# A change to a kernel

A Trainium2 kernel in raw Bass. Each change is traced through the code before it is run; then its result is given, and at the end why.

## The inputs

The reference program's inputs, by name, type and shape:

~~~text
L0_attn_hidden_states: float32 [4, 256, 512]
L0_attn_Wq: float32 [512, 4096]
L0_attn_bq: float32 [4096]
L0_attn_Wk: float32 [512, 4096]
L0_attn_bk: float32 [4096]
L0_attn_Wv: float32 [512, 4096]
L0_attn_bv: float32 [4096]
L0_attn_Wo: float32 [4096, 512]
L0_attn_bo: float32 [512]
L0_attn_gq: float32 [4096]
L0_attn_gk: float32 [4096]
L0_ffn_lora_A: float32 [8, 16, 512]
L0_ffn_lora_B: float32 [8, 512, 16]
L0_ffn_W: float32 [512, 512]
L0_ffn_bias: float32 [512]
L0_ffn_lora_weights: float32 [8]
L0_c: float32 [4, 512]
L0_wmod: float32 [512, 3072]
~~~

## The kernel

This version passes the check below. Parts that the changes do not touch are left out, as marked.

~~~python
import concourse.bass as bass
from concourse import mybir
from concourse.alu_op_type import AluOpType as ALU
from contextlib import ExitStack
F32 = mybir.dt.float32
F32R = mybir.dt.float32r
ACT = mybir.ActivationFunctionType
AX = mybir.AxisListType
B, S, D = 4, 256, 512
H, HD = 32, 128
INNER = H * HD
T = B * S
P = 128
KT = D // P
NT = T // P
QT = S // P
HALF = T // 2
NG = H // 2
UNITS = 2 * B
NU = NG * UNITS
LN_EPS, RMS_EPS = 1e-5, 1e-6
SOFTMAX_SCALE = HD ** -0.5
NR, RANK = 8, 16
LORA_SCALE = 2.0
PARTS = ((0, 0), (0, 1), (1, 0))
SA, CA, GA, SB, CB, GB = range(6)
def after(eng, sem, n):
    if isinstance(n, int) and n <= 0:
        return
    eng.wait_ge(sem, n)
def loop_peeled(eng, n, body):
    body(0)
    with eng.Fori(1, n - 1) as i:
        body(i)
    body(n - 1)
def adaln_block(nc, x, wq, bq, wk, bk, wv, bv, wo, bo, gq, gk, lora_a, lora_b, w_ffn, b_ffn,
                lora_w, c, wmod, out):
    ctx = ExitStack()
    with ctx:
        def sb(name, shape, dt=F32):
            return ctx.enter_context(nc.sbuf_tensor(name, shape, dt))
        def sem(name):
            return ctx.enter_context(nc.semaphore(name))
        qk_dram = nc.dram_tensor("qk_spill", [H, 2, P, T], F32, kind="Internal").ap()
        gate_dram = nc.dram_tensor("gate_rows", [2, B, D], F32, kind="Internal").ap()
        hT = [sb("hT_hi", [P, KT, T], F32R), sb("hT_lo", [P, KT, T], F32R)]
        attn = sb("attn", [P, NT, D])
# ... lines 48 to 67 left out
        mod2 = sb("mod2", [P, 2, KT, B])
        stats = sb("stats", [P, NT, 6])
        mv = sb("mv", [P, NT, 2])
        norm = sb("norm", [P, 4, NT])
# ... lines 72 to 84 left out
        x_sb = qk_raw[:, :, :, :].rearrange("p j w t -> p (j w t)").rearrange("p (n d) -> p n d", n=NT)
        wmod_a = attn[:, :, :].rearrange("p n d -> p (n d)").rearrange("p (k m) -> p k m", k=KT)
        wmod_b = wstage[:, :].rearrange("p (k m) -> p k m", k=KT)
# ... lines 88 to 95 left out
        gates = wstage[:, :].rearrange("p (g b d) -> p g b d", g=2, b=B)
        bias_bc = wo_raw[:, 0, :]
# ... lines 98 to 100 left out
        bank = [ctx.enter_context(nc.psum_tensor(f"bank{i}", [P, 512], F32)) for i in range(8)]
# ... lines 102 to 104 left out
        aux_bank = [bank[6], bank[7]]
        x_in = [sem(f"x_in{i}") for i in range(NT // 2)]
        small_in, mod_in = sem("small_in"), sem("mod_in")
# ... lines 108 to 113 left out
        mod_mm, mod_ready = sem("mod_mm"), sem("mod_ready")
# ... lines 115 to 123 left out
        wv_hi, wv_lo, wo_hi, wo_lo = sem("wv_hi_done"), sem("wv_lo_done"), sem("wo_hi_done"), sem("wo_lo_done")
# ... lines 125 to 130 left out
        v_mm, v_hi, v_lo = sem("v_mm"), sem("v_hi_done"), sem("v_lo_done")
        wo_mm, attn_added = sem("wo_mm"), sem("attn_added")
        ffn_in, ffn_mm, ffn_hi, ffn_lo = sem("ffn_in"), sem("ffn_mm"), sem("ffn_hi"), sem("ffn_lo")
        gate_stored, gate_in, bias_in, x_again = sem("gate_stored"), sem("gate_in"), sem("bias_in"), sem("x_again")
        gate_ready, gate_w_in = sem("gate_ready"), sem("gate_w_in")
        var2, root2, xn2, h2_mm, h2_affine, h2_hi, h2_lo = (
            sem("var2"), sem("root2"), sem("xn2"), sem("h2_mm"), sem("h2_affine"), sem("h2_hi"), sem("h2_lo"))
        hl_mm, hl_hi, hl_lo = sem("hl_mm"), sem("hl_hi"), sem("hl_lo")
        bias_gated, x_biased, out_mm, out_gated, out_ready, stored = (
            sem("bias_gated"), sem("x_biased"), sem("out_mm"), sem("out_gated"), sem("out_ready"), sem("stored"))
        x_tiles = x.rearrange("b (q p) d -> p (b q) d", p=P)
        out_tiles = out.rearrange("b (q p) d -> p (b q) d", p=P)
        wmod_t = wmod.rearrange("(k p) m -> p k m", p=P)
# ... lines 144 to 146 left out
        def at(ap, i):
            if isinstance(i, int):
                return ap[i]
            return ap[bass.ds(i, 1)].rearrange("o ... -> (o ...)") if len(ap.shape) == 1 else drop(ap[bass.ds(i, 1)])
        def drop(ap):
            names = "abcdefg"[:len(ap.shape) - 1]
            return ap.rearrange(f"o {' '.join(names)} -> (o {names[0]}) {' '.join(names[1:])}")
        block = ctx.enter_context(nc.Block())
        @block.sync
        def _(sp):
            for t in range(0, NT, 2):
                sp.dma_start(x_sb[:, t:t + 2, :], x_tiles[:, t:t + 2, :]).then_inc(x_in[t // 2], 16)
            def load_w(h, j):
                for w in range(2):
                    sp.dma_start(w_raw[:, j, w], at(w_t[w], h)).then_inc(w_in[j], 16)
            for j in range(2):
                load_w(j, j)
            def pair_a(g):
                for j in range(2):
                    h = 2 * g + j
                    if not (isinstance(g, int) and g == NG - 1):
                        after(sp, w_lo, 2 * h + 2)
                        load_w(h + 2, j)
                    for w in range(2):
                        after(sp, scaled, 4 * h + 2 * w + 2)
                        sp.dma_start(at(qk_dram, h)[w], qk_raw[:, j, w, :]).then_inc(spilled[j], 16)
            loop_peeled(sp, NG, pair_a)
            after(sp, w_lo, 2 * H)
            sp.dma_start(wmod_b[:, :, :], wmod_t[:, :, SB * D:(CB + 1) * D]).then_inc(mod_in, 16)
            def load_qk(g, j):
                for w in range(2):
                    sp.dma_start(qk_raw[:, j, w, :], at(qk_dram, 2 * g + j)[w]).then_inc(qk_in[j], 16)
            for j in range(2):
                after(sp, spilled[j], 32 * NG)
            for j in range(2):
                load_qk(0, j)
            after(sp, rms_mm, 1)
            sp.dma_start(attn[:, :, :], bo.rearrange("(a b d) -> a b d", a=1, b=1).to_broadcast([P, NT, D])).then_inc(bo_in, 16)
            def pair_b(g):
                last = isinstance(g, int) and g == NG - 1
                if not last:
                    for j in range(2):
                        after(sp, qk_lo, 2 * (2 * g + j) + 2)
                        load_qk(g + 1, j)
            loop_peeled(sp, NG, pair_b)
            after(sp, qk_lo, 2 * (H - 1))
            sp.dma_start(ffn_raw, w_ffn.rearrange("(o p) d -> p o d", p=P)).then_inc(ffn_in, 16)
            after(sp, qk_lo, 2 * H)
            sp.dma_start(lora_a_raw, lora_a.rearrange("n r d -> (n r) d")).then_inc(ffn_in, 16)
            for n in range(NR):
                sp.dma_start(lora_b_raw.rearrange("p (o n r) -> p o n r", n=NR, r=RANK)[:, :, n, :],
                             lora_b[n].rearrange("(o p) r -> p o r", p=P)).then_inc(ffn_in, 16)
            after(sp, wo_lo, NG)
            sp.dma_start(bias_bc, b_ffn.rearrange("(a d) -> a d", a=1).to_broadcast([P, D])).then_inc(bias_in, 16)
            after(sp, ffn_mm, 6)
            for t in range(0, NT, 2):
                sp.dma_start(x_sb[:, t:t + 2, :], x_tiles[:, t:t + 2, :]).then_inc(x_again, 16)
            after(sp, gate_ready, 2)
            sp.dma_start(gate_dram.rearrange("g b d -> b g d"), gate_row[:, :, :]).then_inc(gate_stored, 16)
            sp.wait_ge(gate_stored, 16)
            for g in range(2):
                sp.dma_start(gates[:, g], gate_dram[g].rearrange("(a b) d -> a b d", a=1).to_broadcast([P, B, D])).then_inc(gate_in, 16)
            for t in range(NT):
                after(sp, out_ready, t + 1)
                sp.dma_start(out_tiles[:, t, :], attn[:, t, :]).then_inc(stored, 16)
            sp.wait_ge(stored, 16 * NT)
        @block.gpsimd
        def _(pool):
            nc.gpsimd.memset(ones[:], 1.0).then_inc(ones_ready, 1)
            nc.gpsimd.memset(ident[:], 0.0).then_inc(ident_ready, 1)
            pool.wait_ge(ident_ready, 1)
            nc.gpsimd.affine_select(out=ident[:], in_=ident[:], compare_op=ALU.not_equal, fill=1.0, base=0,
                                    pattern=[[-1, P]], channel_multiplier=1).then_inc(ident_ready, 1)
# ... lines 220 to 231 left out
            def split_lo(dst, raw, hi, done):
                nc.gpsimd.tensor_tensor(dst, raw, hi.bitcast(F32), ALU.subtract).then_inc(done, 1)
            def norm_k(g, j):
                after(pool, qk_in[j], 32 * (g + 1))
                nc.gpsimd.tensor_tensor(qk_raw[:, j, 1, :], qk_raw[:, j, 1, :], rk[:, :], ALU.mult).then_inc(k_normed, 1)
            def lo_qk(g, j):
                for w in range(2):
                    after(pool, qk_hi, 2 * (2 * g + j) + w + 1)
                    split_lo(qks[1][:, j, w, :], qk_raw[:, j, w, :], qks[0][:, j, w, :], qk_lo)
            def lo_wv(g):
                after(pool, wv_hi, g + 1)
                split_lo(wvs[1][:, :, :], wv_raw[:, :, :], wvs[0][:, :, :], wv_lo)
            def lo_wo(g):
                after(pool, wo_hi, g + 1)
                split_lo(wos[1][:, :, :], wo_raw[:, :, :], wos[0][:, :, :], wo_lo)
# ... lines 247 to 252 left out
            def pair_b(g):
                last = isinstance(g, int) and g == NG - 1
                if not last:
                    after(pool, wv_lo, g + 1)
                    pool.dma_start(wv_raw[:, :, :], at(wv_t, g + 1)).then_inc(wv_in, 16)
                    norm_k(g + 1, 0)
                    lo_wv(g + 1)
                    lo_qk(g + 1, 0)
                lo_wo(g)
                if not last:
                    after(pool, wo_lo, g + 1)
                    pool.dma_start(wo_raw[:, :, :], at(wo_t, g + 1)).then_inc(wo_in, 16)
                    norm_k(g + 1, 1)
                    lo_qk(g + 1, 1)
                else:
                    after(pool, mod_ready, 4)
                    for i, m in enumerate((GA, GB)):
                        pool.dma_start(wmod_b[:, :, i * D:(i + 1) * D], wmod_t[:, :, m * D:(m + 1) * D]).then_inc(gate_w_in, 16)
            loop_peeled(pool, NG, pair_b)
            pool.wait_ge(gate_in, 32)
            pool.wait_ge(bias_in, 16)
            for b in range(B):
                after(pool, x_biased, 2 * b - 2)
                nc.gpsimd.tensor_tensor(gb_bias[:, b % 2], gates[:, 1, b], bias_bc, ALU.mult).then_inc(bias_gated, 1)
                pool.wait_ge(bias_gated, b + 1)
                for t in (2 * b, 2 * b + 1):
                    pool.wait_ge(xn2, t + 1)
                    nc.gpsimd.tensor_tensor(x_sb[:, t], x_sb[:, t], gb_bias[:, b % 2], ALU.add).then_inc(x_biased, 1)
        @block.scalar
        def _(act):
# ... lines 283 to 314 left out
            def hi_copy(dst, src, done):
                nc.scalar.activation(dst, src, ACT.Copy).then_inc(done, 1)
            def hi_wv(g):
                after(act, wv_in, 16 * (g + 1))
                after(act, v_mm, 8 * g)
                hi_copy(wvs[0][:, :, :], wv_raw[:, :, :], wv_hi)
            def hi_wo(g):
                after(act, wo_in, 16 * (g + 1))
                after(act, wo_mm, 8 * g)
                hi_copy(wos[0][:, :, :], wo_raw[:, :, :], wo_hi)
# ... lines 325 to 334 left out
            def hi_v(n, s):
                after(act, v_mm, n + 1)
                hi_copy(v[0][:, s, :], aux_bank[s % 2][:, 0:2 * HD], v_hi)
# ... lines 338 to 346 left out
            def hi_pT(u, i):
                after(act, pT_mm, u + 1)
                after(act, o_mm, u - 1)
                hi_copy(pT[0][:, i % 2, :, :], pT_bank[i % 2][:, :].rearrange("p (k q) -> p k q", k=QT), pT_hi)
            def hi_o(u, i, h):
                j, b = divmod(i, B)
                after(act, o_mm, u + 1)
                if b == 0:
                    after(act, vec_now_b, h + 1)
                nc.scalar.activation(oT[0][:, j, b * S:(b + 1) * S], o_bank[i % 2][:, 0:S], ACT.Identity,
                                     bias=vec_now[:, j, 4:5]).then_inc(o_hi, 1)
            hi_wv(0)
            loop_peeled(act, NG, pair_a)
            for s in range(2):
                hi_v(s, s)
            act.wait_ge(rms_var, 1)
            nc.scalar.activation(rms[:, 1, :], rms[:, 0, :], ACT.Sqrt).then_inc(rms_root, 1)
            hi_qk(0, 0, 0)
            for s in range(2, 4):
# ... lines 366 to 375 left out
            def pair_b(g):
                first, last = isinstance(g, int) and g == 0, isinstance(g, int) and g == NG - 1
                for i in range(UNITS):
                    u = UNITS * g + i
                    if not (last and i + 1 >= UNITS):
                        hi_pT(u + 1, (i + 1) % UNITS)
                    if i == 0 and not last:
                        hi_wv(g + 1)
                    if i in (1, 2) and not last:
                        hi_qk(g + 1, 0, i - 1)
                    if i == 4:
                        hi_wo(g)
                    if i in (5, 6) and not last:
                        hi_qk(g + 1, 1, i - 5)
                    if not (last and i + 3 >= UNITS):
                        exp(g, u + 3, (i + 3) % UNITS)
                    hi_o(u, i, 2 * g + i // B)
                    if i >= B and not last:
                        for t in range(2):
                            s = 2 * (i - B) + t
                            hi_v(8 * (g + 1) + s, s)
                    if i >= B and last:
                        for n in (2 * (i - B), 2 * (i - B) + 1):
                            hi_ffn(n)
            def hi_ffn(n):
                if n >= 6:
                    return
                act.wait_ge(ffn_mm, n + 1)
                ps = aux_bank[n % 2]
                if n < 4:
                    hi_copy(ffnT[0][:, n, :], ps[:, :], ffn_hi)
                elif n == 4:
                    hi_copy(aT[0], ps[:, :], ffn_hi)
                else:
                    act.wait_ge(dve_step, 1)
                    nc.scalar.activation(bT[0], ps[:, :], ACT.Copy, scale=lora_coef[:, 1:2]).then_inc(ffn_hi, 1)
            loop_peeled(act, NG, pair_b)
            def root(b):
                act.wait_ge(var2, b + 1)
                nc.scalar.activation(norm[:, 1, 2 * b:2 * b + 2], norm[:, 0, 2 * b:2 * b + 2], ACT.Sqrt).then_inc(root2, 1)
            def affine(b):
                for half in range(2):
                    n = 2 * b + half
                    act.wait_ge(h2_mm, n + 1)
                    after(act, h2_lo, n - 1)
                    for i in range(2):
                        k = 2 * half + i
                        nc.scalar.activation(h2_tmp[:, n % 2, i * S:(i + 1) * S], bank[half][:, i * S:(i + 1) * S],
                                             ACT.Identity, scale=mod2[:, 1, k, b:b + 1],
                                             bias=mod2[:, 0, k, b:b + 1]).then_inc(h2_affine, 1)
                    act.wait_ge(h2_affine, 2 * n + 2)
                    nc.scalar.activation(hT[0][:, 2 * half:2 * half + 2, b * S:(b + 1) * S],
                                         h2_tmp[:, n % 2, :].rearrange("p (k t) -> p k t", k=2), ACT.Copy).then_inc(h2_hi, 1)
            def hi_hl(b):
                act.wait_ge(hl_mm, b + 1)
                hi_copy(hlT[0][:, b * S:(b + 1) * S], bank[2 + b % 2][:, 0:S], hl_hi)
            for b in range(B + 2):
                if b < B:
                    root(b)
                if 1 <= b <= B:
                    affine(b - 1)
                if b >= 2:
                    hi_hl(b - 2)
        @block.vector
        def _(dve):
            steps = [0]
            def link(ins):
                steps[0] += 1
                ins.then_inc(dve_step, 1)
                dve.wait_ge(dve_step, steps[0])
            def newton(y, var, tmp):
                link(nc.vector.tensor_tensor(tmp, y, y, ALU.mult))
                link(nc.vector.tensor_tensor(tmp, tmp, var, ALU.mult))
                link(nc.vector.tensor_scalar(tmp, tmp, -0.5, 1.5, ALU.mult, ALU.add))
                return nc.vector.tensor_tensor(y, y, tmp, ALU.mult)
# ... lines 451 to 474 left out
            def modulation(dst, ps, n):
                cols = ps[:, 0:2 * KT * B].rearrange("p (m k b) -> p m k b", m=2, k=KT)
                dve.wait_ge(mod_mm, n + 1)
                nc.vector.tensor_copy(dst[:, 0], cols[:, 0]).then_inc(mod_ready, 1)
                nc.vector.tensor_scalar(dst[:, 1], cols[:, 1], 1.0, None, ALU.add).then_inc(mod_ready, 1)
# ... lines 480 to 489 left out
            def take_vectors(h, j, done):
                src = vec[:, :, h:h + 1] if isinstance(h, int) else vec[:, :, bass.ds(h, 1)]
                nc.vector.tensor_scalar(vec_now[:, j, :], src.rearrange("p a o -> p (a o)"), 1.0, None, ALU.mult).then_inc(done, 1)
# ... lines 493 to 523 left out
            def lo_v(n, s):
                after(dve, v_hi, n + 1)
                nc.vector.tensor_tensor(v[1][:, s, :], aux_bank[s % 2][:, 0:2 * HD], v[0][:, s, :].bitcast(F32),
                                        ALU.subtract).then_inc(v_lo, 1)
# ... lines 528 to 547 left out
            def maxima(u, i):
                b = i % B
                after(dve, score_mm, u + 1)
                nc.vector.tensor_reduce(rowmax[:, i % 2, :], s_bank[i % 2][:, :].rearrange("p (q s) -> p q s", q=QT),
                                        AX.X, ALU.max).then_inc(max_done, 1)
                after(dve, max_done, u + 1)
                nc.vector.tensor_tensor(negmax[:, i % 2, :], rowmax[:, i % 2, :], qscale[:, 1, QT * b:QT * (b + 1)],
                                        ALU.mult).then_inc(negmax_done, 1)
            def normalise(u, i):
                after(dve, exp_done, QT * (u + 1))
                nc.vector.reciprocal(rowinv[:, i % 2, :], rowsum[:, i % 2, :]).then_inc(inv_done, 1)
                after(dve, inv_done, u + 1)
                for q in range(QT):
                    last = nc.vector.tensor_scalar(prob[:, i % 2, q, :], prob[:, i % 2, q, :], rowinv[:, i % 2, q:q + 1],
                                                   None, ALU.mult)
                last.then_inc(prob_ready, 1)
            def lo_pT(u, i):
                after(dve, pT_hi, u + 1)
                nc.vector.tensor_tensor(pT[1][:, i % 2, :, :], pT_bank[i % 2][:, :].rearrange("p (k q) -> p k q", k=QT),
                                        pT[0][:, i % 2, :, :].bitcast(F32), ALU.subtract).then_inc(pT_lo, 1)
            def lo_o(u, i, h):
                j, b = divmod(i, B)
                after(dve, o_hi, u + 1)
                after(dve, vec_now_b, h + 1)
                nc.vector.scalar_tensor_tensor(out=oT[1][:, j, b * S:(b + 1) * S], in0=o_bank[i % 2][:, 0:S],
                                               scalar=vec_now[:, j, 4:5], in1=oT[0][:, j, b * S:(b + 1) * S].bitcast(F32),
                                               op0=ALU.add, op1=ALU.subtract).then_inc(o_lo, 1)
            def add_attn(g, t):
                after(dve, wo_mm, 8 * g + t + 1)
                nc.vector.tensor_tensor(attn[:, t, :], aux_bank[t % 2][:, :], attn[:, t, :], ALU.add).then_inc(attn_added, 1)
            maxima(0, 0)
            maxima(1, 1)
            modulation(mod2, bank[3], 1)
            normalise(0, 0)
            normalise(1, 1)
            lo_pT(0, 0)
# ... lines 584 to 586 left out
            def pair_b(g):
                first, last = isinstance(g, int) and g == 0, isinstance(g, int) and g == NG - 1
                for i in range(UNITS):
                    u = UNITS * g + i
                    if not (last and i + 1 >= UNITS):
                        lo_pT(u + 1, (i + 1) % UNITS)
                    if not (last and i + 3 >= UNITS):
                        maxima(u + 3, (i + 3) % UNITS)
                    if i < B and not first:
                        for t in (2 * i, 2 * i + 1):
                            add_attn(g - 1, t)
                    if not (last and i + 3 >= UNITS):
                        normalise(u + 3, (i + 3) % UNITS)
                    if i % B == 0:
                        after(dve, o_hi, UNITS * (g - 1) + i + B)
                        take_vectors(2 * g + i // B, i // B, vec_now_b)
                    lo_o(u, i, 2 * g + i // B)
                    if i >= B and not last:
                        for s in (2 * (i - B), 2 * (i - B) + 1):
                            lo_v(8 * (g + 1) + s, s)
                    if i >= B and last:
                        for n in (2 * (i - B), 2 * (i - B) + 1):
                            lo_ffn(n)
            def lo_ffn(n):
                ps = aux_bank[n % 2]
                if n < 6:
                    dve.wait_ge(ffn_hi, n + 1)
                if n < 4:
                    nc.vector.tensor_tensor(ffnT[1][:, n, :], ps[:, :], ffnT[0][:, n, :].bitcast(F32), ALU.subtract).then_inc(ffn_lo, 1)
                elif n == 4:
                    nc.vector.tensor_tensor(aT[1], ps[:, :], aT[0].bitcast(F32), ALU.subtract).then_inc(ffn_lo, 1)
                elif n == 5:
                    nc.vector.scalar_tensor_tensor(out=bT[1], in0=ps[:, :], scalar=lora_coef[:, 1:2], in1=bT[0].bitcast(F32),
                                                   op0=ALU.mult, op1=ALU.subtract).then_inc(ffn_lo, 1)
                else:
                    m = n - 6
                    dve.wait_ge(ffn_mm, n + 1)
                    link(nc.vector.tensor_copy(gate_row[:, m, :], ps[0:B, :]))
                    link(nc.vector.tensor_scalar(gate_sign[:, m, :], gate_row[:, m, :], 0.0, 2.0, ALU.is_ge, ALU.mult))
                    link(nc.vector.tensor_scalar(gate_sign[:, m, :], gate_sign[:, m, :], 1.0, None, ALU.subtract))
                    link(nc.vector.tensor_tensor(gate_row[:, m, :], gate_row[:, m, :], gate_sign[:, m, :], ALU.mult))
                    nc.vector.scalar_tensor_tensor(out=gate_row[:, m, :], in0=gate_row[:, m, :], scalar=0.25,
                                                   in1=gate_sign[:, m, :], op0=ALU.max, op1=ALU.mult).then_inc(gate_ready, 1)
            loop_peeled(dve, NG, pair_b)
            def residual(b):
                for t in (2 * b, 2 * b + 1):
                    add_attn(NG - 1, t)
                    dve.wait_ge(attn_added, 8 * (NG - 1) + t + 1)
                    link(nc.vector.tensor_tensor(attn[:, t, :], attn[:, t, :], gates[:, 0, b, :], ALU.mult))
                    link(nc.vector.tensor_tensor(x_sb[:, t, :], attn[:, t, :], x_sb[:, t, :], ALU.add))
                    link(nc.vector.bn_stats(stats[:, t, :], x_sb[:, t, :]))
                    link(nc.vector.bn_aggr(mv[:, t, :], stats[:, t, :]))
                nc.vector.tensor_scalar(norm[:, 0, 2 * b:2 * b + 2], mv[:, 2 * b:2 * b + 2, 1], LN_EPS, None, ALU.add).then_inc(var2, 1)
            def normed(b):
                two = slice(2 * b, 2 * b + 2)
                dve.wait_ge(root2, b + 1)
                link(nc.vector.reciprocal(norm[:, 2, two], norm[:, 1, two]))
                link(newton(norm[:, 2, two], norm[:, 0, two], norm[:, 3, two]))
                for t in (2 * b, 2 * b + 1):
                    nc.vector.tensor_scalar(attn[:, t, :], x_sb[:, t, :], mv[:, t, 0:1], norm[:, 2, t:t + 1],
                                            ALU.subtract, ALU.mult).then_inc(xn2, 1)
            def lo_h2(b):
                for half in range(2):
                    n = 2 * b + half
                    dve.wait_ge(h2_hi, n + 1)
                    part = (slice(None), slice(2 * half, 2 * half + 2), slice(b * S, (b + 1) * S))
                    nc.vector.tensor_tensor(hT[1][part], h2_tmp[:, n % 2, :].rearrange("p (k t) -> p k t", k=2),
                                            hT[0][part].bitcast(F32), ALU.subtract).then_inc(h2_lo, 1)
            def lo_hl(b):
                dve.wait_ge(hl_hi, b + 1)
                nc.vector.tensor_tensor(hlT[1][:, b * S:(b + 1) * S], bank[2 + b % 2][:, 0:S],
                                        hlT[0][:, b * S:(b + 1) * S].bitcast(F32), ALU.subtract).then_inc(hl_lo, 1)
            def finish(b):
                for t in (2 * b, 2 * b + 1):
                    dve.wait_ge(out_mm, t + 1)
                    nc.vector.tensor_tensor(attn[:, t, :], bank[4 + t % 2][:, :], gates[:, 1, b, :], ALU.mult).then_inc(out_gated, 1)
                    dve.wait_ge(out_gated, t + 1)
                    dve.wait_ge(x_biased, t + 1)
                    nc.vector.tensor_tensor(attn[:, t, :], attn[:, t, :], x_sb[:, t, :], ALU.add).then_inc(out_ready, 1)
            dve.wait_ge(gate_in, 32)
            dve.wait_ge(x_again, 16 * (NT // 2))
            for b in range(B + 3):
                if b < B:
                    residual(b)
                if b >= 1 and b - 1 < B:
                    lo_h2(b - 1)
                if b < B:
                    normed(b)
                if b >= 2 and b - 2 < B:
                    lo_hl(b - 2)
                if b >= 3:
                    finish(b - 3)
        @block.tensor
        def _(pe):
            mm = nc.tensor.matmul
            def product(out_, lhs, rhs, steps):
                n = len(steps) * len(PARTS)
                for i, (k, (a, b)) in enumerate([(k, p) for k in steps for p in PARTS]):
                    last = mm(out_, lhs(a, k), rhs(b, k), start=i == 0, stop=i == n - 1)
                return last
# ... lines 687 to 691 left out
            for i in range(5):
                last = nc.tensor.transpose(bank[2][:, i * H:(i + 1) * H], vec_rows[:, i, :], ident[0:H, 0:H])
            last.then_inc(vec_mm, 1)
            def mod_columns(ps, w):
                for m in range(2 * KT):
                    for k in range(KT):
                        last = mm(ps[:, m * B:(m + 1) * B], w[:, k, m * P:(m + 1) * P], cT[:, k, :],
                                  start=k == 0, stop=k == KT - 1)
                return last
            def x_transposes(n):
                half, k = divmod(n, KT)
                pe.wait_ge(xn_ready, 4 * half + 4)
                for t in range(4):
                    last = nc.tensor.transpose(bank[n][:, t * P:(t + 1) * P], x_sb[:, 4 * half + t, k * P:(k + 1) * P], ident[:])
                last.then_inc(hT_mm, 1)
# ... lines 707 to 732 left out
            def values(g, s):
                n = 8 * g + s
                after(pe, wv_lo, g + 1)
                if s < 2 and isinstance(g, int) and g == 0:
                    pe.wait_ge(scaled, 4 * H)
                elif s >= 2 or (isinstance(g, int) and g == 1):
                    after(pe, v_lo, n - 1)
                else:
                    after(pe, attn_added, 8 * (g - 2) + 6 + s + 1)
                product(aux_bank[s % 2][:, 0:2 * HD], lambda a, k: hT[a][:, k, s * P:(s + 1) * P],
                        lambda b, k: wvs[b][:, k, :], range(KT)).then_inc(v_mm, 1)
# ... lines 744 to 758 left out
            def scores(g, u, i):
                j, b = divmod(i, B)
                if b == 0:
                    after(pe, qk_lo, 2 * (2 * g + j) + 2)
                for q in range(QT):
                    rows = slice(b * S + q * P, b * S + (q + 1) * P)
                    last = product(s_bank[i % 2][:, q * S:(q + 1) * S], lambda a, _: qks[a][:, j, 0, rows],
                                   lambda a, _: qks[a][:, j, 1, b * S:(b + 1) * S], [0])
                last.then_inc(score_mm, 1)
            def transposes(u, i):
                after(pe, prob_ready, u + 1)
                after(pe, pT_lo, u - 1)
                for k in range(QT):
                    for q in range(QT):
                        last = nc.tensor.transpose(pT_bank[i % 2][:, k * S + q * P:k * S + (q + 1) * P],
                                                   prob[:, i % 2, q, k * P:(k + 1) * P], ident[:])
                last.then_inc(pT_mm, 1)
            def weigh(g, u, i):
                j, b = divmod(i, B)
                after(pe, pT_lo, u + 1)
                after(pe, v_lo, 8 * g + 2 * b + 2)
                after(pe, o_lo, u - 1)
                product(o_bank[i % 2][:, 0:S], lambda a, k: v[a][:, 2 * b + k, j * HD:(j + 1) * HD],
                        lambda a, k: pT[a][:, i % 2, k, :], range(QT)).then_inc(o_mm, 1)
            def project(g, t):
                after(pe, wo_lo, g + 1)
                after(pe, o_lo, 8 * g + B + t // 2 + 1)
                if t >= 2:
                    after(pe, attn_added, 8 * g + t - 1)
                elif isinstance(g, int) and g == NG - 1:
                    pe.wait_ge(gate_ready, 2)
                else:
                    after(pe, v_lo, 8 * (g + 1) + 6 + t + 1)
                product(aux_bank[t % 2][:, :], lambda a, j: oT[a][:, j, t * P:(t + 1) * P],
                        lambda a, j: wos[a][:, j, :], range(2)).then_inc(wo_mm, 1)
            def ffn_weights(n):
                ps = aux_bank[n % 2]
                if n == 0:
                    pe.wait_ge(ffn_in, 16 * (2 + NR))
                if n < 2:
                    pe.wait_ge(attn_added, 8 * (NG - 2) + 6 + n + 1)
                elif n < 6:
                    pe.wait_ge(ffn_lo, n - 1)
                else:
                    pe.wait_ge(ffn_lo, n - 1)
                    pe.wait_ge(gate_w_in, 32)
                if n < 6:
                    for i in range(KT):
                        src = (ffn_raw[:, i, n * P:(n + 1) * P] if n < 4 else
                               (lora_a_raw if n == 4 else lora_b_raw)[:, i * P:(i + 1) * P])
                        last = nc.tensor.transpose(ps[:, i * P:(i + 1) * P], src, ident[:])
                else:
                    for k in range(KT):
                        last = mm(ps[0:B, :], cT[:, k, :], wmod_b[:, k, (n - 6) * D:(n - 5) * D],
                                  start=k == 0, stop=k == KT - 1)
                last.then_inc(ffn_mm, 1)
            pe.wait_ge(rk_ready, 2)
            scores(0, 0, 0)
            scores(0, 1, 1)
            pe.wait_ge(mod_in, 32)
            mod_columns(bank[3], wmod_b).then_inc(mod_mm, 1)
            transposes(0, 0)
            scores(0, 2, 2)
            def pair_b(g):
                first, last = isinstance(g, int) and g == 0, isinstance(g, int) and g == NG - 1
                for i in range(UNITS):
                    u = UNITS * g + i
                    if not (last and i + 1 >= UNITS):
                        transposes(u + 1, (i + 1) % UNITS)
                    if not (last and i + 3 >= UNITS):
                        scores(g + (i + 3) // UNITS, u + 3, (i + 3) % UNITS)
                    if i < B and not first:
                        for t in (2 * i, 2 * i + 1):
                            project(g - 1, t)
                    weigh(g, u, i)
                    if i >= B and not last:
                        for s in (2 * (i - B), 2 * (i - B) + 1):
                            values(g + 1, s)
                    if i >= B and last:
                        for n in (2 * (i - B), 2 * (i - B) + 1):
                            ffn_weights(n)
            loop_peeled(pe, NG, pair_b)
            for t in range(2):
                project(NG - 1, t)
            def h2_transposes(b):
                pe.wait_ge(xn2, 2 * b + 2)
                for half in range(2):
                    n = 2 * b + half
                    after(pe, h2_affine, 2 * (n - 2) + 2)
                    for i in range(2):
                        for q in range(QT):
                            k = 2 * half + i
                            last = nc.tensor.transpose(bank[half][:, i * S + q * P:i * S + (q + 1) * P],
                                                       attn[:, 2 * b + q, k * P:(k + 1) * P], ident[:])
                    last.then_inc(h2_mm, 1)
            def lora_down(b):
                pe.wait_ge(h2_lo, 2 * b + 2)
                after(pe, hl_lo, b - 1)
                product(bank[2 + b % 2][:, 0:S], lambda a, k: aT[a][:, k * P:(k + 1) * P],
                        lambda a, k: hT[a][:, k, b * S:(b + 1) * S], range(KT)).then_inc(hl_mm, 1)
            def ffn(b):
                for t in (2 * b, 2 * b + 1):
                    ps = bank[4 + t % 2]
                    after(pe, out_gated, t - 1)
                    rows = slice(t * P, (t + 1) * P)
                    for k in range(KT):
                        for a, c_ in PARTS:
                            mm(ps[:, :], hT[a][:, k, rows], ffnT[c_][:, k, :], start=k == 0 and a == c_, stop=False)
                    pe.wait_ge(hl_lo, b + 1)
                    for i, (a, c_) in enumerate(PARTS):
                        last = mm(ps[:, :], hlT[a][:, rows], bT[c_], start=False, stop=i == len(PARTS) - 1)
                    last.then_inc(out_mm, 1)
            for b in range(B + 2):
                if b + 1 < B:
                    for t in (2 * b + 2, 2 * b + 3):
                        project(NG - 1, t)
                if b < B:
                    h2_transposes(b)
                if 1 <= b <= B:
                    lora_down(b - 1)
                if b >= 2:
                    ffn(b - 2)
_INS = ["L0_attn_hidden_states", "L0_attn_Wq", "L0_attn_bq", "L0_attn_Wk", "L0_attn_bk", "L0_attn_Wv", "L0_attn_bv",
        "L0_attn_Wo", "L0_attn_bo", "L0_attn_gq", "L0_attn_gk", "L0_ffn_lora_A", "L0_ffn_lora_B", "L0_ffn_W",
        "L0_ffn_bias", "L0_ffn_lora_weights", "L0_c", "L0_wmod"]
def kernel(**inputs):
# ... lines 885 to 889 left out
    for name in _INS:
        a = np.ascontiguousarray(inputs[name])
        arrays[f"in_{name}"] = a
        args.append(nc.dram_tensor(f"in_{name}", a.shape, mybir.dt.from_np(a.dtype), kind="ExternalInput").ap())
    args.append(nc.dram_tensor("out_x", (B, S, D), F32, kind="ExternalOutput").ap())
# ... lines 895 to 898 left out
~~~

## The check

Each version is built for the chip and then run in the instruction-level simulator with its race detector on. The run must end, and the outputs must be finite and agree with the reference within bounds. A version can fail by a data race, a semaphore race, a deadlock, NaN or inf, wrong values, a read of memory that it has not written, or a refusal by the build. The simulator fills memory that was never written with NaN and refuses most reads of bytes that still belong to an earlier tile.

## Change 1, to the kernel above

~~~diff
--- before.py
+++ after.py
@@ -24,6 +24,7 @@
 LORA_SCALE = 2.0
 PARTS = ((0, 0), (0, 1), (1, 0))
 SA, CA, GA, SB, CB, GB = range(6)
+LAST_PAIR = {0: (6, 7), 1: (0, 1), 2: (2, 3), 3: (4, 5)}
 def after(eng, sem, n):
     if isinstance(n, int) and n <= 0:
         return
@@ -131,8 +132,11 @@
         v_mm, v_hi, v_lo = sem("v_mm"), sem("v_hi_done"), sem("v_lo_done")
         wo_mm, attn_added = sem("wo_mm"), sem("attn_added")
         ffn_in, ffn_mm, ffn_hi, ffn_lo = sem("ffn_in"), sem("ffn_mm"), sem("ffn_hi"), sem("ffn_lo")
-        gate_stored, gate_in, bias_in, x_again = sem("gate_stored"), sem("gate_in"), sem("bias_in"), sem("x_again")
+        gate_stored, gate_in, bias_in, x_again = (
+            sem("gate_stored"), sem("gate_in"), sem("bias_in"), [sem(f"x_again{i}") for i in range(B)])
+        gate_mm = sem("gate_mm")
         gate_ready, gate_w_in = sem("gate_ready"), sem("gate_w_in")
+        attn_gated, x_under, last_gated, x_done = sem("attn_gated"), sem("x_under"), sem("last_gated"), sem("x_done")
         var2, root2, xn2, h2_mm, h2_affine, h2_hi, h2_lo = (
             sem("var2"), sem("root2"), sem("xn2"), sem("h2_mm"), sem("h2_affine"), sem("h2_hi"), sem("h2_lo"))
         hl_mm, hl_hi, hl_lo = sem("hl_mm"), sem("hl_hi"), sem("hl_lo")
@@ -188,6 +192,10 @@
                     for j in range(2):
                         after(sp, qk_lo, 2 * (2 * g + j) + 2)
                         load_qk(g + 1, j)
+                if isinstance(g, int) and g == 0:
+                    after(sp, mod_ready, 4)
+                    for i, m in enumerate((GA, GB)):
+                        sp.dma_start(wmod_b[:, :, i * D:(i + 1) * D], wmod_t[:, :, m * D:(m + 1) * D]).then_inc(gate_w_in, 16)
             loop_peeled(sp, NG, pair_b)
             after(sp, qk_lo, 2 * (H - 1))
             sp.dma_start(ffn_raw, w_ffn.rearrange("(o p) d -> p o d", p=P)).then_inc(ffn_in, 16)
@@ -196,16 +204,16 @@
             for n in range(NR):
                 sp.dma_start(lora_b_raw.rearrange("p (o n r) -> p o n r", n=NR, r=RANK)[:, :, n, :],
                              lora_b[n].rearrange("(o p) r -> p o r", p=P)).then_inc(ffn_in, 16)
-            after(sp, wo_lo, NG)
-            sp.dma_start(bias_bc, b_ffn.rearrange("(a d) -> a d", a=1).to_broadcast([P, D])).then_inc(bias_in, 16)
-            after(sp, ffn_mm, 6)
-            for t in range(0, NT, 2):
-                sp.dma_start(x_sb[:, t:t + 2, :], x_tiles[:, t:t + 2, :]).then_inc(x_again, 16)
             after(sp, gate_ready, 2)
             sp.dma_start(gate_dram.rearrange("g b d -> b g d"), gate_row[:, :, :]).then_inc(gate_stored, 16)
             sp.wait_ge(gate_stored, 16)
             for g in range(2):
                 sp.dma_start(gates[:, g], gate_dram[g].rearrange("(a b) d -> a b d", a=1).to_broadcast([P, B, D])).then_inc(gate_in, 16)
+            after(sp, ffn_mm, 6)
+            for t in range(0, NT, 2):
+                sp.dma_start(x_sb[:, t:t + 2, :], x_tiles[:, t:t + 2, :]).then_inc(x_again[t // 2], 16)
+            after(sp, wo_lo, NG)
+            sp.dma_start(bias_bc, b_ffn.rearrange("(a d) -> a d", a=1).to_broadcast([P, D])).then_inc(bias_in, 16)
             for t in range(NT):
                 after(sp, out_ready, t + 1)
                 sp.dma_start(out_tiles[:, t, :], attn[:, t, :]).then_inc(stored, 16)
@@ -264,12 +272,14 @@
                     pool.dma_start(wo_raw[:, :, :], at(wo_t, g + 1)).then_inc(wo_in, 16)
                     norm_k(g + 1, 1)
                     lo_qk(g + 1, 1)
-                else:
-                    after(pool, mod_ready, 4)
-                    for i, m in enumerate((GA, GB)):
-                        pool.dma_start(wmod_b[:, :, i * D:(i + 1) * D], wmod_t[:, :, m * D:(m + 1) * D]).then_inc(gate_w_in, 16)
             loop_peeled(pool, NG, pair_b)
             pool.wait_ge(gate_in, 32)
+            for t in range(NT):
+                pool.wait_ge(attn_added, 8 * (NG - 2) + t + 1)
+                pool.wait_ge(x_again[t // 2], 16)
+                nc.gpsimd.tensor_tensor(attn[:, t], attn[:, t], gates[:, 0, t // QT], ALU.mult).then_inc(attn_gated, 1)
+                pool.wait_ge(attn_gated, t + 1)
+                nc.gpsimd.tensor_tensor(attn[:, t], attn[:, t], x_sb[:, t], ALU.add).then_inc(x_under, 1)
             pool.wait_ge(bias_in, 16)
             for b in range(B):
                 after(pool, x_biased, 2 * b - 2)
@@ -355,6 +365,9 @@
                     after(act, vec_now_b, h + 1)
                 nc.scalar.activation(oT[0][:, j, b * S:(b + 1) * S], o_bank[i % 2][:, 0:S], ACT.Identity,
                                      bias=vec_now[:, j, 4:5]).then_inc(o_hi, 1)
+            def root(b):
+                act.wait_ge(var2, b + 1)
+                nc.scalar.activation(norm[:, 1, 2 * b:2 * b + 2], norm[:, 0, 2 * b:2 * b + 2], ACT.Sqrt).then_inc(root2, 1)
             hi_wv(0)
             loop_peeled(act, NG, pair_a)
             for s in range(2):
@@ -394,9 +407,11 @@
                         for t in range(2):
                             s = 2 * (i - B) + t
                             hi_v(8 * (g + 1) + s, s)
-                    if i >= B and last:
-                        for n in (2 * (i - B), 2 * (i - B) + 1):
+                    if last:
+                        for n in LAST_PAIR.get(i, ()):
                             hi_ffn(n)
+                        if i > B + 1:
+                            root(i - B - 2)
             def hi_ffn(n):
                 if n >= 6:
                     return
@@ -410,9 +425,6 @@
                     act.wait_ge(dve_step, 1)
                     nc.scalar.activation(bT[0], ps[:, :], ACT.Copy, scale=lora_coef[:, 1:2]).then_inc(ffn_hi, 1)
             loop_peeled(act, NG, pair_b)
-            def root(b):
-                act.wait_ge(var2, b + 1)
-                nc.scalar.activation(norm[:, 1, 2 * b:2 * b + 2], norm[:, 0, 2 * b:2 * b + 2], ACT.Sqrt).then_inc(root2, 1)
             def affine(b):
                 for half in range(2):
                     n = 2 * b + half
@@ -429,13 +441,12 @@
             def hi_hl(b):
                 act.wait_ge(hl_mm, b + 1)
                 hi_copy(hlT[0][:, b * S:(b + 1) * S], bank[2 + b % 2][:, 0:S], hl_hi)
-            for b in range(B + 2):
-                if b < B:
-                    root(b)
-                if 1 <= b <= B:
-                    affine(b - 1)
-                if b >= 2:
-                    hi_hl(b - 2)
+            root(B - 1)
+            affine(0)
+            for b in range(B):
+                if b + 1 < B:
+                    affine(b + 1)
+                hi_hl(b)
         @block.vector
         def _(dve):
             steps = [0]
@@ -575,9 +586,28 @@
             def add_attn(g, t):
                 after(dve, wo_mm, 8 * g + t + 1)
                 nc.vector.tensor_tensor(attn[:, t, :], aux_bank[t % 2][:, :], attn[:, t, :], ALU.add).then_inc(attn_added, 1)
+            def residual(b):
+                for t in (2 * b, 2 * b + 1):
+                    dve.wait_ge(wo_mm, 8 * (NG - 1) + t + 1)
+                    dve.wait_ge(x_under, t + 1)
+                    nc.vector.tensor_tensor(x_sb[:, t, :], aux_bank[t % 2][:, :], gates[:, 0, b, :], ALU.mult).then_inc(last_gated, 1)
+                    dve.wait_ge(last_gated, t + 1)
+                    nc.vector.tensor_tensor(x_sb[:, t, :], x_sb[:, t, :], attn[:, t, :], ALU.add).then_inc(x_done, 1)
+                    dve.wait_ge(x_done, t + 1)
+                    link(nc.vector.bn_stats(stats[:, t, :], x_sb[:, t, :]))
+                    last = nc.vector.bn_aggr(mv[:, t, :], stats[:, t, :])
+                link(last)
+                nc.vector.tensor_scalar(norm[:, 0, 2 * b:2 * b + 2], mv[:, 2 * b:2 * b + 2, 1], LN_EPS, None, ALU.add).then_inc(var2, 1)
+            def normed(b):
+                two = slice(2 * b, 2 * b + 2)
+                dve.wait_ge(root2, b + 1)
+                link(nc.vector.reciprocal(norm[:, 2, two], norm[:, 1, two]))
+                link(newton(norm[:, 2, two], norm[:, 0, two], norm[:, 3, two]))
+                for t in (2 * b, 2 * b + 1):
+                    nc.vector.tensor_scalar(attn[:, t, :], x_sb[:, t, :], mv[:, t, 0:1], norm[:, 2, t:t + 1],
+                                            ALU.subtract, ALU.mult).then_inc(xn2, 1)
             maxima(0, 0)
             maxima(1, 1)
-            modulation(mod2, bank[3], 1)
             normalise(0, 0)
             normalise(1, 1)
             lo_pT(0, 0)
@@ -604,9 +634,15 @@
                     if i >= B and not last:
                         for s in (2 * (i - B), 2 * (i - B) + 1):
                             lo_v(8 * (g + 1) + s, s)
-                    if i >= B and last:
-                        for n in (2 * (i - B), 2 * (i - B) + 1):
+                    if first and i == B - 1:
+                        modulation(mod2, aux_bank[0], 1)
+                    if last:
+                        for n in LAST_PAIR.get(i, ()):
                             lo_ffn(n)
+                        if i > B:
+                            residual(i - B - 1)
+                        if i == UNITS - 1:
+                            normed(0)
             def lo_ffn(n):
                 ps = aux_bank[n % 2]
                 if n < 6:
@@ -620,7 +656,7 @@
                                                    op0=ALU.mult, op1=ALU.subtract).then_inc(ffn_lo, 1)
                 else:
                     m = n - 6
-                    dve.wait_ge(ffn_mm, n + 1)
+                    dve.wait_ge(gate_mm, m + 1)
                     link(nc.vector.tensor_copy(gate_row[:, m, :], ps[0:B, :]))
                     link(nc.vector.tensor_scalar(gate_sign[:, m, :], gate_row[:, m, :], 0.0, 2.0, ALU.is_ge, ALU.mult))
                     link(nc.vector.tensor_scalar(gate_sign[:, m, :], gate_sign[:, m, :], 1.0, None, ALU.subtract))
@@ -628,23 +664,6 @@
                     nc.vector.scalar_tensor_tensor(out=gate_row[:, m, :], in0=gate_row[:, m, :], scalar=0.25,
                                                    in1=gate_sign[:, m, :], op0=ALU.max, op1=ALU.mult).then_inc(gate_ready, 1)
             loop_peeled(dve, NG, pair_b)
-            def residual(b):
-                for t in (2 * b, 2 * b + 1):
-                    add_attn(NG - 1, t)
-                    dve.wait_ge(attn_added, 8 * (NG - 1) + t + 1)
-                    link(nc.vector.tensor_tensor(attn[:, t, :], attn[:, t, :], gates[:, 0, b, :], ALU.mult))
-                    link(nc.vector.tensor_tensor(x_sb[:, t, :], attn[:, t, :], x_sb[:, t, :], ALU.add))
-                    link(nc.vector.bn_stats(stats[:, t, :], x_sb[:, t, :]))
-                    link(nc.vector.bn_aggr(mv[:, t, :], stats[:, t, :]))
-                nc.vector.tensor_scalar(norm[:, 0, 2 * b:2 * b + 2], mv[:, 2 * b:2 * b + 2, 1], LN_EPS, None, ALU.add).then_inc(var2, 1)
-            def normed(b):
-                two = slice(2 * b, 2 * b + 2)
-                dve.wait_ge(root2, b + 1)
-                link(nc.vector.reciprocal(norm[:, 2, two], norm[:, 1, two]))
-                link(newton(norm[:, 2, two], norm[:, 0, two], norm[:, 3, two]))
-                for t in (2 * b, 2 * b + 1):
-                    nc.vector.tensor_scalar(attn[:, t, :], x_sb[:, t, :], mv[:, t, 0:1], norm[:, 2, t:t + 1],
-                                            ALU.subtract, ALU.mult).then_inc(xn2, 1)
             def lo_h2(b):
                 for half in range(2):
                     n = 2 * b + half
@@ -663,19 +682,15 @@
                     dve.wait_ge(out_gated, t + 1)
                     dve.wait_ge(x_biased, t + 1)
                     nc.vector.tensor_tensor(attn[:, t, :], attn[:, t, :], x_sb[:, t, :], ALU.add).then_inc(out_ready, 1)
-            dve.wait_ge(gate_in, 32)
-            dve.wait_ge(x_again, 16 * (NT // 2))
-            for b in range(B + 3):
+            residual(B - 1)
+            for b in range(B + 1):
+                if b + 1 < B:
+                    normed(b + 1)
                 if b < B:
-                    residual(b)
-                if b >= 1 and b - 1 < B:
-                    lo_h2(b - 1)
-                if b < B:
-                    normed(b)
-                if b >= 2 and b - 2 < B:
-                    lo_hl(b - 2)
-                if b >= 3:
-                    finish(b - 3)
+                    lo_h2(b)
+                    lo_hl(b)
+                if b >= 1:
+                    finish(b - 1)
         @block.tensor
         def _(pe):
             mm = nc.tensor.matmul
@@ -692,8 +707,8 @@
             for i in range(5):
                 last = nc.tensor.transpose(bank[2][:, i * H:(i + 1) * H], vec_rows[:, i, :], ident[0:H, 0:H])
             last.then_inc(vec_mm, 1)
-            def mod_columns(ps, w):
-                for m in range(2 * KT):
+            def mod_columns(ps, w, tiles=range(2 * KT)):
+                for m in tiles:
                     for k in range(KT):
                         last = mm(ps[:, m * B:(m + 1) * B], w[:, k, m * P:(m + 1) * P], cT[:, k, :],
                                   start=k == 0, stop=k == KT - 1)
@@ -733,6 +748,8 @@
             def values(g, s):
                 n = 8 * g + s
                 after(pe, wv_lo, g + 1)
+                if s == 0 and isinstance(g, int) and g == 1:
+                    pe.wait_ge(mod_ready, 4)
                 if s < 2 and isinstance(g, int) and g == 0:
                     pe.wait_ge(scaled, 4 * H)
                 elif s >= 2 or (isinstance(g, int) and g == 1):
@@ -783,10 +800,18 @@
             def project(g, t):
                 after(pe, wo_lo, g + 1)
                 after(pe, o_lo, 8 * g + B + t // 2 + 1)
-                if t >= 2:
+                if isinstance(g, int) and g == NG - 1:
+                    if t < 2:
+                        pe.wait_ge(ffn_lo, 4 + t + 1)
+                    else:
+                        pe.wait_ge(last_gated, t - 1)
+                elif isinstance(g, int) and g == NG - 2 and t >= 2:
+                    if t < 4:
+                        pe.wait_ge(gate_ready, t - 1)
+                    else:
+                        pe.wait_ge(ffn_lo, t - 3)
+                elif t >= 2:
                     after(pe, attn_added, 8 * g + t - 1)
-                elif isinstance(g, int) and g == NG - 1:
-                    pe.wait_ge(gate_ready, 2)
                 else:
                     after(pe, v_lo, 8 * (g + 1) + 6 + t + 1)
                 product(aux_bank[t % 2][:, :], lambda a, j: oT[a][:, j, t * P:(t + 1) * P],
@@ -795,13 +820,9 @@
                 ps = aux_bank[n % 2]
                 if n == 0:
                     pe.wait_ge(ffn_in, 16 * (2 + NR))
-                if n < 2:
-                    pe.wait_ge(attn_added, 8 * (NG - 2) + 6 + n + 1)
-                elif n < 6:
-                    pe.wait_ge(ffn_lo, n - 1)
-                else:
-                    pe.wait_ge(ffn_lo, n - 1)
+                if n == 6:
                     pe.wait_ge(gate_w_in, 32)
+                pe.wait_ge(attn_added, 8 * (NG - 2) + (n - 6 if n >= 6 else n + 2) + 1)
                 if n < 6:
                     for i in range(KT):
                         src = (ffn_raw[:, i, n * P:(n + 1) * P] if n < 4 else
@@ -811,12 +832,10 @@
                     for k in range(KT):
                         last = mm(ps[0:B, :], cT[:, k, :], wmod_b[:, k, (n - 6) * D:(n - 5) * D],
                                   start=k == 0, stop=k == KT - 1)
-                last.then_inc(ffn_mm, 1)
+                last.then_inc(ffn_mm if n < 6 else gate_mm, 1)
             pe.wait_ge(rk_ready, 2)
             scores(0, 0, 0)
             scores(0, 1, 1)
-            pe.wait_ge(mod_in, 32)
-            mod_columns(bank[3], wmod_b).then_inc(mod_mm, 1)
             transposes(0, 0)
             scores(0, 2, 2)
             def pair_b(g):
@@ -830,15 +849,25 @@
                     if i < B and not first:
                         for t in (2 * i, 2 * i + 1):
                             project(g - 1, t)
+                    if last:
+                        for n in LAST_PAIR.get(i, ()):
+                            ffn_weights(n)
+                    if i < B and first:
+                        if i == 0:
+                            pe.wait_ge(mod_in, 32)
+                            pe.wait_ge(v_lo, 8)
+                        last_mm = mod_columns(aux_bank[0], wmod_b, (2 * i, 2 * i + 1))
+                        if i == B - 1:
+                            last_mm.then_inc(mod_mm, 1)
                     weigh(g, u, i)
                     if i >= B and not last:
                         for s in (2 * (i - B), 2 * (i - B) + 1):
                             values(g + 1, s)
-                    if i >= B and last:
-                        for n in (2 * (i - B), 2 * (i - B) + 1):
-                            ffn_weights(n)
+                    if i > B and last:
+                        for t in (2 * (i - B - 1), 2 * (i - B - 1) + 1):
+                            project(g, t)
             loop_peeled(pe, NG, pair_b)
-            for t in range(2):
+            for t in range(NT - 2, NT):
                 project(NG - 1, t)
             def h2_transposes(b):
                 pe.wait_ge(xn2, 2 * b + 2)
@@ -868,16 +897,14 @@
                     for i, (a, c_) in enumerate(PARTS):
                         last = mm(ps[:, :], hlT[a][:, rows], bT[c_], start=False, stop=i == len(PARTS) - 1)
                     last.then_inc(out_mm, 1)
-            for b in range(B + 2):
+            h2_transposes(0)
+            for b in range(B):
                 if b + 1 < B:
-                    for t in (2 * b + 2, 2 * b + 3):
-                        project(NG - 1, t)
-                if b < B:
-                    h2_transposes(b)
-                if 1 <= b <= B:
-                    lora_down(b - 1)
-                if b >= 2:
-                    ffn(b - 2)
+                    h2_transposes(b + 1)
+                lora_down(b)
+                if b >= 1:
+                    ffn(b - 1)
+            ffn(B - 1)
 _INS = ["L0_attn_hidden_states", "L0_attn_Wq", "L0_attn_bq", "L0_attn_Wk", "L0_attn_bk", "L0_attn_Wv", "L0_attn_bv",
         "L0_attn_Wo", "L0_attn_bo", "L0_attn_gq", "L0_attn_gk", "L0_ffn_lora_A", "L0_ffn_lora_B", "L0_ffn_W",
         "L0_ffn_bias", "L0_ffn_lora_weights", "L0_c", "L0_wmod"]
~~~

### Trace

1. The hunks in order.
- Constant `LAST_PAIR` maps units 0 to 3 to ffn steps (6,7), (0,1), (2,3), (4,5).
- Semaphores: `x_again` becomes four; `gate_mm`, `attn_gated`, `x_under`, `last_gated`, `x_done` are new.
- Sync: the gate weights load into `wmod_b` in pair 0. At the tail the gates come first, then `x_sb`, then `bias_bc`.
- Pool: the gate load is removed. A loop over NT gates `attn` and adds `x_sb`.
- Scalar: `root` is defined earlier, `hi_ffn` is moved, `root` is called inside the last pair, and the tail is rewritten.
- Vector: `residual` is rewritten, `normed` is only moved, and calls of both now stand in the last pair. `modulation` reads `aux_bank[0]` in pair 0, and gate steps wait on `gate_mm`. The tail is reordered.
- Tensor: `mod_columns` is split over units 0 to 3 of pair 0 into `aux_bank[0]`. `project`, `values` and `ffn_weights` get new waits. `project(NG-1, t)` moves to units 5 to 7, and the tail is reordered.

2. Does the new use of `aux_bank[0]` in pair 0 collide? PE waits `mod_in` 32 and `v_lo` 8 before unit 0's columns, so all eight value tiles have been drained. The last column group increments `mod_mm` to 2, and `modulation(mod2, aux_bank[0], 1)` waits for 2. The next writer is `values(1, 0)`, which waits `mod_ready` 4. `values(1, 1)` uses the other bank. Each column group starts and stops before the next begins, so clearing written-bits harms no open sum. DVE reaches `modulation` after `lo_o` of unit 3, and PE issued the columns before `weigh` 3. Closed.

3. Is `wmod_b` overwritten too soon? SP waits `mod_ready` 4 before the gate loads. The readers `ffn_weights(6)` and `(7)` follow `gate_w_in` 32. The `gates` broadcast into `wstage` follows `gate_ready` 2, which follows both products. Any other alias of `wstage` is in lines left out.

4. Do the aux banks alternate safely in the last pair (NG-1 = 15)?
- `project(14,0)` and `(14,1)` wait `v_lo` 127 and 128.
- `ffn_weights(6)` waits `attn_added` 113 and `(7)` waits 114, the adds of t=0 and 1.
- `project(14,2)` and `(14,3)` wait `gate_ready` 1 and 2.
- Steps 0 and 1 wait 115 and 116; `project(14,4)` and `(14,5)` wait `ffn_lo` 1 and 2.
- Steps 2 and 3 wait 117 and 118; `project(14,6)` and `(14,7)` wait `ffn_lo` 3 and 4.
- Steps 4 and 5 wait 119 and 120; `project(15,0)` and `(15,1)` wait `ffn_lo` 5 and 6.
- From t=2 on, `last_gated` t-1 names the read of the tile two earlier in the same bank.

Every wait names the last reader of its bank. Closed.

5. Can the last pair lock up in units 0 to 3? PE unit 1 needs `gate_ready`, which DVE makes after `lo_o` 0. That needs `weigh` 0, issued in unit 0. PE unit 1 then needs `attn_added` 115, which DVE makes from `project(14,2)`, already issued. `ffn_in` 160 comes from loads that SP issues before its `gate_ready` wait. No cycle. `ffnT`, `aT` and `bT` are now written earlier, while scores of units 5 to 7 are still to come; their placement is in lines left out, so nothing is claimed.

6. Does `oT` survive? `project(14, 2i)` and `(14, 2i+1)` still precede `weigh` of unit i on PE, and `hi_o` overwrites that block only after `o_mm`. The Trainium skill's TensorE page says matmuls complete in program order. Closed.

7. Are `attn` and `x_sb` ordered among Pool, DVE and DMA? SP reloads `x_sb` after `ffn_mm` 6. Pool waits `gate_in` 32, `attn_added` 112+t+1 and `x_again[t // 2]` 16, and waits on `attn_gated` between its two operations. DVE waits `x_under` t+1 before writing `x_sb[:, t]`. Then `last_gated` and `x_done` order its own chain. The sum is product*gate + (attn*gate + x), the old value. The first multiply has one PSUM input and Pool has none. Closed.

8. Is the first `bn_aggr` of a pair unordered with the variance add? Only the second is linked. The Trainium skill calls the Vector queue strict FIFO, and its same-engine warning is lifted by a semaphore or by an intervening operation. Here `link(last)` waits on a later instruction. `normalise` signals two writes through its last one in the same manner. Closed with little doubt.

9. Are the Vector calls complete? In the last pair `if i > B` gives `residual(0)`, `(1)`, `(2)` at i = 5, 6, 7. The line `residual(B - 1)` gives 3. `var2` reaches 4. `normed(0)` runs at i=7, and the tail runs `normed(b + 1)` for b = 0, 1, 2. All four are present, and they wait `root2` 1, 2, 3, 4.

10. Are the Scalar calls complete? The line is `if i > B + 1: root(i - B - 2)` with B = 4. At i=5 it is false. At i=6 it calls `root(0)`, at i=7 `root(1)`, and UNITS = 8 ends the loop. After the loop comes a single `root(B - 1)`, which is `root(3)`. The old loop `for b in range(B + 2)`, which called `root(b)` for all b < B, is removed, and the new tail loop calls only `affine` and `hi_hl`. So `root(2)` is never issued. Could an omitted Scalar line supply it? `root` was formerly defined after `loop_peeled(act, NG, pair_b)`, and the omitted lines are unchanged ones before that point, so they did not call it.

11. What follows? `root2` gets increments from 0, 1 and 3 only, a final value of 3. `root(3)` waits `var2` 4, which DVE reaches after `residual(3)`, so that call runs. DVE tail:
- b=0: `normed(1)` waits 2, which is met.
- b=1: `normed(2)` waits `root2` 3. The increment of `root(3)` meets it, but `norm[:, 1, 4:6]` was not refreshed. `norm` is a tensor shared with the first normalisation, whose lines are left out, so these bytes probably hold old finite roots. That would give wrong numbers.
- `lo_h2(1)`, `lo_hl(1)` and `finish(0)` proceed on `affine(1)` and the PE products.
- b=2: `normed(3)` waits `root2` 4. Nothing remains to raise it.

12. Does anything else release that wait? Pool stops at `xn2` 7, PE at `xn2` 8 in `h2_transposes(3)`, and Scalar at `h2_mm` 7 in `affine(3)`. SP stops at an `out_ready` value not reached. No engine holds another `root2` increment. The stop is certain on every schedule.

13. Ranking. The missing `root(2)` leaves `root2` at 3 against a wait for 4, so the run cannot end. The stale columns in `normed(2)` are met slightly earlier, but would end the run first only if those bytes were unwritten or drove the result to NaN. The outputs are never complete enough to compare. The unseen aliases of step 5 remain a lesser doubt. The forecast is a hang in the tail, at DVE's `dve.wait_ge(root2, b + 1)` with b = 3.

Verdict before the run: it deadlocks (chance of passing: 2 in 100).

### Result

The version deadlocked.

~~~text
DeadlockException: Deadlock detected!
simulate(): machine quiescent with 18 timeline(s) still parked — deadlock:
  core 0 I-1160: parked on SemWait { wait: SyncWait { sync_type: semaphore, id: 192, ant_name: Some("h2_mm"), wait_mode: sem_ge_imm, wait_value: Some(7), wait_reg: None }, receive_overhead_ns: 4 }
  core 0 I-2179: parked on SemWait { wait: SyncWait { sync_type: semaphore, id: 190, ant_name: Some("root2"), wait_mode: sem_ge_imm, wait_value: Some(4), wait_reg: None }, receive_overhead_ns: 7 }
  core 0 I-250: parked on SemWait { wait: SyncWait { sync_type: semaphore, id: 203, ant_name: Some("out_ready"), wait_mode: sem_ge_imm, wait_value: Some(3), wait_reg: None }, receive_overhead_ns: 0 }
  core 0 I-4003: parked on SemWait { wait: SyncWait { sync_type: semaphore, id: 191, ant_name: Some("xn2"), wait_mode: sem_ge_imm, wait_value: Some(8), wait_reg: None }, receive_overhead_ns: 12 }
[cut]
~~~

## Trying a fix

Step 10 found the missing `root(2)`, and step 11 its arithmetic: instruction I-2179 waits for `root2` 4 and only three increments exist. `h2_mm` 7, `xn2` 8 and `out_ready` 3 are the followers. The message is cut after four of 18 parked timelines. A repair must issue `root(B - 2)` on Scalar before `root(B - 1)`.

~~~diff
--- before.py
+++ after.py
@@ -442,4 +442,5 @@
                 act.wait_ge(hl_mm, b + 1)
                 hi_copy(hlT[0][:, b * S:(b + 1) * S], bank[2 + b % 2][:, 0:S], hl_hi)
+            root(B - 2)
             root(B - 1)
             affine(0)
~~~

Scalar now issues `root(0)` to `root(3)`, so `root2` reaches 4 and columns 4:6 are fresh before `normed(2)`. The new call waits for `var2` 3, raised by `residual(2)` in unit 7, which needs nothing from Scalar after the loop. The tail orders of PE, Scalar and DVE then interleave without a cycle. The remaining risk is the earlier writing of `ffnT`, `aT` and `bT`, whose placement is left out, and it is moderate. Chance of passing: 85 in 100.

The patched version passed the check.

The pass confirms that the run ends and its outputs agree; the patched version was not run on a chip. The patch cures the fault, because batch 2 gets both its root and its increment. It gives up no part of the change. `if i > B:` with `root(i - B - 1)` would be another place to mend, untried. The pass tests the other hunks only together, and the forecast's risk about `ffnT`, `aT` and `bT` was a guess at left-out lines.

## Why change 1 failed

The deciding rule comes from the code: a `wait_ge` for a count needs increments that add up to at least that count, and it does not tell whose they are. The removed loop `for b in range(B + 2)` protected these lines, since it called `root(b)` for each batch. A chip would be harmed too: the Trainium skill's page on debugging hangs names unsatisfiable semaphore waits as a cause. That chip outcome is not run.

The trace in hindsight. The forecast was right. Step 10 decided it by counting `root(0)`, `root(1)` and `root(3)`, and steps 11 and 12 follow the count to the parked waits. Step 12 gives no number for SP; `finish(0)` leaves `out_ready` at 2, so the wait is for 3. Steps 3 and 5 left aliases in unseen lines open, and step 11's old finite roots in `norm` are a guess. The patched version keeps every other line, so under this check those aliases and step 8's unlinked `bn_aggr` raise no objection. The stale columns named in step 11 have the same cause, and the patched version does not have them.

To carry over. When a loop of per-batch calls is split between a pipelined last pair and a tail, list the arguments that each part issues and check that every batch occurs once. A cumulative wait can be met by another batch's increment, so compare the final count as well.
